# Attention loop of the macaron kernel: PSUM bank rotation for the scores and a new schedule for the query products

A Trainium2 kernel in raw Bass, reviewed for correctness before it was run.

## The reference

~~~python
import numpy as np
import jax
import jax.numpy as jnp
def _softmax(x, axis=-1):
    return jax.nn.softmax(x, axis=axis)
def _gelu(x):
    return jax.nn.gelu(x, approximate=True)
def _silu(x):
    return jax.nn.silu(x)
def _sigmoid(x):
    return jax.nn.sigmoid(x)
def _layernorm(x, axis=-1, eps=1e-05):
    m = jnp.mean(x, axis=axis, keepdims=True)
    v = jnp.var(x, axis=axis, keepdims=True)
    return (x - m) / jnp.sqrt(v + eps)
def _scatter_add(tgt, idx, src, axis=0):
    return tgt.at[idx].add(src)
def _segment_sum(src, seg, n):
    return jax.ops.segment_sum(src, seg, n)
kernel_name = 'mk_macaron_d1_jaxref_r8_b28879'
def setup_inputs(seed: int=0):
    np.random.seed(seed)
    _w = jnp.asarray
    def _L0_attn_setup():
        import jax, jax.numpy as jnp
        import numpy as np
        D_MODEL = 256
        D_HEAD = 128
        N_HEADS = 16
        D_LATENT = 64
        B = 2
        S = 256
        key = jax.random.key(seed)
        ks = jax.random.split(key, 6)
        sc = 0.02
        return {'x': jax.random.normal(ks[0], (B, S, D_MODEL), jnp.float32), 'W_down': jax.random.normal(ks[1], (D_LATENT, D_MODEL), jnp.float32) * sc, 'W_uk': jax.random.normal(ks[2], (N_HEADS * D_HEAD, D_LATENT), jnp.float32) * sc, 'W_uv': jax.random.normal(ks[3], (N_HEADS * D_HEAD, D_LATENT), jnp.float32) * sc, 'W_q': jax.random.normal(ks[4], (N_HEADS * D_HEAD, D_MODEL), jnp.float32) * sc, 'W_o': jax.random.normal(ks[5], (D_MODEL, N_HEADS * D_HEAD), jnp.float32) * sc}
    _L0_attn_in = _L0_attn_setup()
    def _L0_ffn_setup():
        import jax, jax.numpy as jnp
        import numpy as np
        import math
        NUM_EXPERTS = 12
        TOP_K = 2
        CAP_FACTOR = 1.25
        key = jax.random.key(seed)
        k0, k1, k2, k3, k4 = jax.random.split(key, 5)
        B, S, H, F = (4, 512, 256, 32)
        hidden_states = jax.random.normal(k0, (B, S, H), jnp.float32)
        gate_w = jax.random.normal(k1, (NUM_EXPERTS, H), jnp.float32) * 0.02
        w1 = jax.random.normal(k2, (NUM_EXPERTS, F, H), jnp.float32) * 0.02
        w2 = jax.random.normal(k3, (NUM_EXPERTS, H, F), jnp.float32) * 0.02
        w3 = jax.random.normal(k4, (NUM_EXPERTS, F, H), jnp.float32) * 0.02
        return dict(hidden_states=hidden_states, gate_w=gate_w, w1=w1, w2=w2, w3=w3)
    _L0_ffn_in = _L0_ffn_setup()
    _d = {'L0_attn_x': _L0_attn_in['x'], 'L0_attn_W_down': _L0_attn_in['W_down'], 'L0_attn_W_uk': _L0_attn_in['W_uk'], 'L0_attn_W_uv': _L0_attn_in['W_uv'], 'L0_attn_W_q': _L0_attn_in['W_q'], 'L0_attn_W_o': _L0_attn_in['W_o'], 'L0_ffn_gate_w': _L0_ffn_in['gate_w'], 'L0_ffn_w1': _L0_ffn_in['w1'], 'L0_ffn_w2': _L0_ffn_in['w2'], 'L0_ffn_w3': _L0_ffn_in['w3']}
    _x0 = _d['L0_attn_x']
    _d['L0_attn_x'] = jax.random.normal(jax.random.fold_in(jax.random.key(seed), 1), (2, 512, 256), dtype=_x0.dtype)
    del _x0
    return _d
def reference(L0_attn_x, L0_attn_W_down, L0_attn_W_uk, L0_attn_W_uv, L0_attn_W_q, L0_attn_W_o, L0_ffn_gate_w, L0_ffn_w1, L0_ffn_w2, L0_ffn_w3):
    def _L0_attn_ref(x, W_down, W_uk, W_uv, W_q, W_o):
        import jax, jax.numpy as jnp
        import numpy as np
        D_MODEL = 256
        D_HEAD = 128
        N_HEADS = 16
        D_LATENT = 64
        B = 2
        S = 256
        b, s, _ = x.shape
        h, dh = (N_HEADS, D_HEAD)
        latents = x @ W_down.T
        keys = latents @ W_uk.T
        values = latents @ W_uv.T
        q = (x @ W_q.T).reshape(b, s, h, dh).transpose(0, 2, 1, 3)
        k = keys.reshape(b, s, h, dh).transpose(0, 2, 1, 3)
        v = values.reshape(b, s, h, dh).transpose(0, 2, 1, 3)
        scores = jnp.einsum('bhqd,bhkd->bhqk', q, k) / jnp.sqrt(jnp.float32(dh))
        causal = jnp.tril(jnp.ones((s, s), dtype=bool))
        scores = jnp.where(causal, scores, -jnp.inf)
        attn = jax.nn.softmax(scores, axis=-1)
        ctx = jnp.einsum('bhqk,bhkd->bhqd', attn, v)
        ctx = ctx.transpose(0, 2, 1, 3).reshape(b, s, h * dh)
        return ctx @ W_o.T
    def _L0_ffn_ref(hidden_states, gate_w, w1, w2, w3):
        import jax, jax.numpy as jnp
        import numpy as np
        import math
        NUM_EXPERTS = 12
        TOP_K = 2
        CAP_FACTOR = 1.25
        B, S, H = hidden_states.shape
        T = B * S
        E = gate_w.shape[0]
        cap = math.ceil(T / E * CAP_FACTOR)
        x = hidden_states.reshape(T, H)
        logits = x @ gate_w.T
        probs = jax.nn.softmax(logits, axis=-1)
        rw, sel = jax.lax.top_k(probs, TOP_K)
        rw = rw / rw.sum(axis=-1, keepdims=True)
        ar_cap = jnp.arange(cap)
        ar_flat = jnp.arange(TOP_K * T, dtype=jnp.int32)
        def per_expert(e, we1, we2, we3):
            mask = sel.T == e
            fm = mask.ravel()
            pos = jnp.cumsum(fm) - 1
            slot_idx = jnp.where(fm & (pos < cap), pos, cap)
            buf = jnp.zeros(cap + 1, jnp.int32).at[slot_idx].set(ar_flat)
            flat = buf[:cap]
            valid = ar_cap < fm.sum()
            tok = flat % T
            slot = flat // T
            xs = x[tok]
            h = jax.nn.silu(xs @ we1.T * (xs @ we3.T)) @ we2.T
            w = jnp.where(valid, rw[tok, slot], 0.0)
            return (tok, h * w[:, None])
        toks, contribs = jax.vmap(per_expert)(jnp.arange(E), w1, w2, w3)
        out = jnp.zeros((T, H), x.dtype).at[toks.ravel()].add(contribs.reshape(-1, H))
        return out.reshape(B, S, H)
    x = L0_attn_x
    x = x + 0.5 * _L0_ffn_ref(_layernorm(x, axis=-1), L0_ffn_gate_w, L0_ffn_w1, L0_ffn_w2, L0_ffn_w3)
    x = x + _L0_attn_ref(_layernorm(x, axis=-1), L0_attn_W_down, L0_attn_W_uk, L0_attn_W_uv, L0_attn_W_q, L0_attn_W_o)
    x = x + 0.5 * _L0_ffn_ref(_layernorm(x, axis=-1), L0_ffn_gate_w, L0_ffn_w1, L0_ffn_w2, L0_ffn_w3)
    return x
_drawn_inputs = setup_inputs
def setup_inputs(seed=0):
    import zlib
    import numpy as np
    out = dict(_drawn_inputs(seed))
    spreads = {}
    factors = {'L0_attn_W_down': 7.206,
     'L0_attn_W_uk': 8.0,
     'L0_attn_W_uv': 6.324,
     'L0_attn_W_q': 8.0,
     'L0_attn_W_o': 6.436,
     'L0_ffn_gate_w': 8.0,
     'L0_ffn_w1': 8.0,
     'L0_ffn_w2': 8.0,
     'L0_ffn_w3': 8.0}
    for name, (base, spread) in spreads.items():
        noise = np.random.default_rng([zlib.crc32(name.encode()), seed]).standard_normal(out[name].shape)
        drawn = base * np.exp(spread * noise) if base else spread * noise
        out[name] = jnp.asarray(drawn.astype(out[name].dtype))
    for name, factor in factors.items():
        out[name] = (out[name] * factor).astype(out[name].dtype)
    return out
~~~

## The kernel before

This version passed the check below.

Parts that the change does not touch are left out, as marked.

~~~python
import concourse.bass as bass
from concourse import mybir
from contextlib import ExitStack
def bass_macaron_moe_mla_moe(
    nc: bass.Bass,
    x_in: bass.AP,
    W_down: bass.AP,
    W_uk: bass.AP,
    W_uv: bass.AP,
    W_q: bass.AP,
    W_o: bass.AP,
    gate_w: bass.AP,
    w1: bass.AP,
    w2: bass.AP,
    w3: bass.AP,
    out: bass.AP,
):
    F32 = mybir.dt.float32
    BF16 = mybir.dt.bfloat16
    FP16 = mybir.dt.float16
    I32 = mybir.dt.int32
    ALU = mybir.AluOpType
    ACT = mybir.ActivationFunctionType
    AX = mybir.AxisListType
    P = 128
    B, SEQ, D = x_in.shape
    T = B * SEQ
    NB = T // P
    SB = SEQ // P
    DC = D // P
    HALF = T // 2
    HB = HALF // P
    E, F, _ = w1.shape
    EF = E * F
    FC = EF // P
    EPC = P // F
    CAP = -(-T * 5 // (E * 4))
    LAT = W_down.shape[0]
    H = W_uk.shape[0] // P
    NP = H // 2
    SCALE = 1.0 / float(P) ** 0.5
    EPS = 1e-5
    HUGE = 1.5e38
    FAR = 3.4e38
    HEAD_UNITS = [[(0, 2, 0), (0, 0, 3 * P)], [(0, 3, 0)], [(0, 1, 0), (1, 1, 2 * P)],
                  [(1, 2, 0), (1, 0, 3 * P)], [(1, 3, 0)]]
    HU = len(HEAD_UNITS)
    UNITS = 2 * HU
    LAST_UNIT = [2, 4]
    SCORE_BANK = [0, 1, 7, 2, 0, 1, 2, 0, 1, 7]
    HELD_BY = [-3, -2, -1, -4, 0, 1, 3, 4, 5, None]
    Y_BANK = [0, 1, 2, 3, 4, 6, 0, 1]
    XT_BANK = [[6, 7], [4, 7]]
    M_BANK = [4, 5, 4, 5]
    N_BANK = [7, 6, 5, 3]
    LAT_BANK = [2, 1]
    FIRST_QUERY_BANK = [4, 0]
    OUT_BANK = [2, 0, 1, 7, 3, 2, 5, 4]
    x_d = x_in.rearrange("b s d -> (b s) d").rearrange("(n p) d -> p n d", p=P)
    out_d = out.rearrange("b s d -> (b s) d").rearrange("(n p) d -> p n d", p=P)
    ctx = ExitStack()
    with ctx:
        def sb(name, shape, dt):
            return ctx.enter_context(nc.sbuf_tensor(name, shape, dt))
        def sem(name):
            return ctx.enter_context(nc.semaphore(name))
# ... lines 67 to 74 left out
        X = sb("X", [P, NB, D], F32)
        xn = sb("xn", [P, NB, D], F32)
        xT = sb("xT", [P, DC, HALF], F32)
        xT_hi = sb("xT_hi", [P, DC, T], FP16)
        xT_lo = sb("xT_lo", [P, DC, T], FP16)
        st = sb("st", [P, NB, 6], F32)
        mv = sb("mv", [P, NB, 2], F32)
# ... lines 82 to 90 left out
        def within_cT(size, dt):
            at = taken[0]
            taken[0] += size * (2 if dt == F32 else 1)
            assert taken[0] <= NP * 2 * NB * P
            piece = cT_flat[:, at:taken[0]]
            return piece.bitcast(F32) if dt == F32 else piece
        hT_hi = within_cT(FC * T, BF16).rearrange("p (j t) -> p j t", j=FC)
        hT_lo = within_cT(FC * T, BF16).rearrange("p (j t) -> p j t", j=FC)
# ... lines 99 to 137 left out
        c_lo = ffn_buf[:, :, :].rearrange("p a n -> p (a n)").bitcast(BF16).rearrange("p (i n c) -> p i n c", i=NP, n=NB)
        Mq = [sb("Mq_hi", [P, DC, H, LAT], BF16), sb("Mq_lo", [P, DC, H, LAT], BF16)]
        Nv = [sb("Nv_hi", [P, NP, D], BF16), sb("Nv_lo", [P, NP, D], BF16)]
        latT_hi = sb("latT_hi", [P, T], BF16)
# ... lines 142 to 147 left out
        pT_lo = sb("pT_lo", [P, 2, SEQ], FP16)
        nmax = sb("nmax", [P, UNITS, 2], F32)
        rsum = sb("rsum", [P, B, SB], F32)
        craw = sb("craw", [P, B, SB, LAT + 1], F32)
        cst = sb("cst", [P, B, SB, LAT], F32)
        bank = [ctx.enter_context(nc.psum_tensor(f"bank{i}", [P, 512], F32)) for i in range(8)]
# ... lines 154 to 239 left out
        N_W = 2 * DC + 3
        GATE_AT = D + DC * LAT
        def turned_lat(part):
            return bank[6][:, :].bitcast(BF16).rearrange("p (n r l) -> p n r l", n=NB, r=2)[:, :, part, :]
        def tokens(t):
            return slice(t * HALF, (t + 1) * HALF)
        def blk(n):
# ... lines 247 to 250 left out
        def _(sp):
# ... lines 252 to 271 left out
            for i in range(NP):
                for t in range(2):
                    for part, ready in enumerate((u_hi, u_lo)):
                        sp.wait_ge(ready, i * 2 + (t + 1))
                        for side in range(2):
                            sp.dma_start(uc[LAT * part:LAT * (part + 1), i * 2 + side:i * 2 + side + 1, tokens(t)],
                                         stage[LAT * side:LAT * (side + 1), part:part + 1, tokens(t)]).then_inc(u_moved[t], 16)
                if i >= 2:
                    sp.wait_ge(clo_ready, B + 2 * B * (i - 1))
# ... lines 281 to 292 left out
        def _(pool):
# ... lines 294 to 376 left out
            def split_second_queries(i):
                pool.wait_ge(u_moved[1], i * 64)
                pool.wait_ge(u_taken, i)
                nc.gpsimd.tensor_copy(stage[:, 0, tokens(1)], u_raw[:, :]).then_inc(u_hi, 1)
                pool.wait_ge(u_hi, i * 2 + 2)
                nc.gpsimd.tensor_tensor(stage[:, 1, tokens(1)], u_raw[:, :], stage[:, 0, tokens(1)], ALU.subtract).then_inc(u_lo, 1)
            for i in range(NP - 1):
                split_second_queries(i + 1)
# ... lines 385 to 389 left out
        def _(act):
# ... lines 391 to 401 left out
            def split_xT(L, t):
                for c in range(DC):
                    act.wait_ge(xT_ps[2 * L], DC * t + c + 1)
                    nc.scalar.copy(xT_hi[:, c, tokens(t)], bank[XT_BANK[t][c]][:, :]).then_inc(xThi_ready[2 * L], 1)
                if t == 0:
                    for c in range(DC):
                        nc.scalar.copy(xT[:, c, :], bank[XT_BANK[0][c]][:, :]).then_inc(xT_32[L], 1)
            def ffn(L):
# ... lines 410 to 414 left out
                def silu(s):
                    t, j = divmod(s, FC)
                    act.wait_ge(z_ready[L], s + 1)
                    nc.scalar.activation(g[:, j, tokens(t)], g[:, j, tokens(t)], ACT.Silu).then_inc(silu_ready[L], 1)
                def split_h(s):
                    t, j = divmod(s, FC)
                    act.wait_ge(hw_ready[L], s + 1)
                    nc.scalar.copy(hT_hi[:, j, tokens(t)], g[:, j, tokens(t)]).then_inc(hThi_ready[L], 1)
                copy_h1(0)
                if L == 0:
# ... lines 425 to 463 left out
            def split_fold(k):
                act.wait_ge(m_ps, k + 1)
                hg, c = divmod(k, DC)
                nc.scalar.activation(Mq[0][:, c, 8 * hg:8 * hg + 8, :].rearrange("p h l -> p (h l)"), bank[M_BANK[k]][:, :],
                                     ACT.Copy, scale=SCALE).then_inc(m_hi, 1)
            def split_tokens(k):
                t, c = divmod(k, DC)
                act.wait_ge(xT_ps[1], k + 1)
                nc.scalar.copy(xT_hi[:, c, tokens(t)], bank[k][:, :]).then_inc(xThi_ready[1], 1)
            def split_W_q(half):
                heads = slice(H // 4 * half, H // 4 * (half + 1))
# ... lines 475 to 477 left out
            nc.scalar.activation(warm[:, :], ident[:, 0:1], ACT.Exp)
            act.wait_ge(woT_ready, 16 * 2 * DC)
            act.wait_ge(ld["wq"], 16)
            split_fold(1)
            for k in range(DC):
                split_tokens(k)
            split_W_q(0)
            def split_N(k):
                act.wait_ge(n_ps, k + 1)
                nc.scalar.copy(Nv[0][:, 2 * k:2 * k + 2, :].rearrange("p h d -> p (h d)"), bank[N_BANK[k]][:, :]).then_inc(n_hi, 1)
            def take_queries(i):
                act.wait_ge(u_lo, i * 2)
                act.wait_ge(u_ps, i * 2 + 2)
                nc.scalar.copy(u_raw[:, :], bank[7][:, :]).then_inc(u_taken, 1)
            def split_queries(i, t):
                if not isinstance(i, int):
                    act.wait_ge(u_moved[t], i * 64)
                act.wait_ge(u_ps, i * 2 + (t + 1))
                nc.scalar.copy(stage[:, 0, tokens(t)], bank[FIRST_QUERY_BANK[t] if isinstance(i, int) and i == 0 else 7][:, :]).then_inc(u_hi, 1)
            def exponent(i, j):
                u = j % UNITS
                act.wait_ge(max_ready, i * UNITS + (j + 1))
                for n, (b, q, at) in enumerate(HEAD_UNITS[u % HU]):
                    cols = slice(at, at + P * (q + 1))
                    last = nc.scalar.activation(prob[:, u % 2, cols], bank[SCORE_BANK[u]][:, cols], ACT.Exp,
                                                bias=nmax[:, u, n:n + 1], scale=-1.0)
                last.then_inc(prob_ready, 1)
            def split(i, j):
                act.wait_ge(pT_ps, i * UNITS + (j + 1))
                nc.scalar.copy(pT_hi[:, j % 2, :], bank[3 + j % 2][:, :]).then_inc(pThi_ready, 1)
            def take_second_context(i, side):
                src = bank[6][:, 0:SB * (LAT + 1)].rearrange("p (q l) -> p q l", q=SB)
                act.wait_ge(clo_ready, i * (2 * B) + (side * B + B))
                act.wait_ge(ctx_ps, i * (2 * B) + (side * B + B))
                nc.scalar.copy(craw[:, 1, :, :], src).then_inc(ctx_free, 1)
            def attention_step(i, j, queries=True):
                side, unit = divmod(j - 1, HU)
                if not beyond(i, j + 3):
                    exponent(i, j + 3)
                if j and unit == LAST_UNIT[1]:
                    take_second_context(i, side)
                if queries and j == 1:
                    split_queries(i + 1, 0)
                if queries and j == 3:
                    take_queries(i + 1)
                if not beyond(i, j + 2):
                    split(i, j + 2)
            def split_latents(t):
                act.wait_ge(lat_ps, t + 1)
                nc.scalar.copy(latT_hi[:, tokens(t)], bank[LAT_BANK[t]][:, :]).then_inc(lat_hi, 1)
            split_N(0)
            for k in range(DC, 2 * DC):
                split_tokens(k)
            split_N(1)
            split_W_q(1)
            act.wait_ge(ld["wuk"], 16)
            nc.scalar.copy(wuk_hl[0], wuk[:, H // 2:H, :]).then_inc(wq_hi, 1)
            split_N(2)
            split_queries(0, 0)
            split_latents(0)
            split_queries(0, 1)
            split_latents(1)
            split_N(3)
            split_fold(2)
            exponent(0, 0)
            exponent(0, 1)
            split_fold(3)
            split(0, 0)
            exponent(0, 2)
            split(0, 1)
            attention_step(0, 0)
            with act.Fori(0, NP - 1) as i:
                for j in range(1, UNITS + 1):
                    attention_step(i, j)
            for j in range(1, UNITS - 2):
                attention_step(NP - 1, j, queries=False)
            def split_last_context(b):
                act.wait_ge(ctx_free, (H - 1) * B + B + b + 1)
                nc.scalar.copy(c_hi[:, NP - 1, SB * b:SB * (b + 1), LAT:2 * LAT], cst[:, b, :, :]).then_inc(chi_last, 1)
            split_last_context(0)
            split_last_context(1)
            layernorm_std(2, 0)
            split_xT(1, 0)
            layernorm_std(2, 1)
            ffn(1)
        @block.vector
        def _(dve):
            steps = [0]
            def link(ins):
                steps[0] += 1
                ins.then_inc(dve_step, 1)
# ... lines 569 to 576 left out
            def statistics(k, n, waited):
                dve.wait_ge(x_added[k], waited)
                nc.vector.bn_stats(st[:, bass.ds(n, 1), :].rearrange("p a s -> p (a s)"),
                                   X[:, bass.ds(n, 1), :].rearrange("p a d -> p (a d)")).then_inc(st_ready, 1)
            def aggregate(i, t):
                half = range(HB * t, HB * (t + 1))
# ... lines 583 to 593 left out
            def split_xT(L):
                for c in range(DC):
                    dve.wait_ge(xThi_ready[2 * L], DC + c + 1)
                    nc.vector.tensor_tensor(xT_lo[:, c, tokens(1)], bank[XT_BANK[1][c]][:, :], xT_hi[:, c, tokens(1)],
                                            ALU.subtract).then_inc(xTlo_ready[2 * L], 1)
            def split_weights(ks):
# ... lines 600 to 613 left out
            def ffn(L):
                def product(s):
                    t, j = divmod(s, FC)
                    dve.wait_ge(h1_ready[L], s + 1)
                    nc.vector.tensor_tensor(g[:, j, tokens(t)], h1c[:, s % 2, :], bank[2 * (s % 2) + 1][:, :],
                                            ALU.mult).then_inc(z_ready[L], 1)
                def weigh(s):
                    t, j = divmod(s, FC)
                    dve.wait_ge(wexp_ps[L], s + 1)
                    dve.wait_ge(silu_ready[L], s + 1)
                    nc.vector.tensor_tensor(g[:, j, tokens(t)], g[:, j, tokens(t)], bank[5 + 2 * (s % 2)][:, :],
                                            ALU.mult).then_inc(hw_ready[L], 1)
                def split_h(s):
                    t, j = divmod(s, FC)
                    dve.wait_ge(hThi_ready[L], s + 1)
                    nc.vector.tensor_tensor(hT_lo[:, j, tokens(t)], g[:, j, tokens(t)], hT_hi[:, j, tokens(t)],
                                            ALU.subtract).then_inc(hTlo_dve[L], 1)
                product(0)
# ... lines 632 to 694 left out
            def split_fold(k):
                dve.wait_ge(m_hi, k + 1)
                hg, c = divmod(k, DC)
                hi, lo = (m[:, c, 8 * hg:8 * hg + 8, :].rearrange("p h l -> p (h l)") for m in Mq)
                nc.vector.scalar_tensor_tensor(out=lo, in0=bank[M_BANK[k]][:, :], scalar=SCALE, in1=hi,
                                               op0=ALU.mult, op1=ALU.subtract).then_inc(m_lo, 1)
            def split_tokens(k):
                t, c = divmod(k, DC)
                dve.wait_ge(xThi_ready[1], k + 1)
                nc.vector.tensor_tensor(xT_lo[:, c, tokens(t)], bank[k][:, :], xT_hi[:, c, tokens(t)],
                                        ALU.subtract).then_inc(xTlo_ready[1], 1)
            for k in range(2):
# ... lines 707 to 709 left out
            def split_N(k):
                dve.wait_ge(n_hi, k + 1)
                hi, lo = (m[:, 2 * k:2 * k + 2, :].rearrange("p h d -> p (h d)") for m in Nv)
                nc.vector.tensor_tensor(lo, bank[N_BANK[k]][:, :], hi, ALU.subtract).then_inc(n_lo, 1)
            def split_queries(i, t):
                dve.wait_ge(u_hi, i * 2 + (t + 1))
                nc.vector.tensor_tensor(stage[:, 1, tokens(t)], bank[FIRST_QUERY_BANK[t] if isinstance(i, int) and i == 0 else 7][:, :], stage[:, 0, tokens(t)],
                                        ALU.subtract).then_inc(u_lo, 1)
            def row_max(i, j):
                u = j % UNITS
                dve.wait_ge(const_step, 2)
                dve.wait_ge(s_ps, i * UNITS + (j + 1))
                parts = HEAD_UNITS[u % HU]
                src = bank[SCORE_BANK[u]]
                for n, (b, q, at) in enumerate(parts):
                    last = nc.vector.tensor_tensor_reduce(
# ... lines 726 to 728 left out
            def split(i, j):
                dve.wait_ge(pThi_ready, i * UNITS + (j + 1))
                nc.vector.tensor_tensor(pT_lo[:, j % 2, :], bank[3 + j % 2][:, :], pT_hi[:, j % 2, :],
                                        ALU.subtract).then_inc(pTlo_ready, 1)
            def take_context(i, side, b):
                src = bank[5 + b][:, 0:SB * (LAT + 1)].rearrange("p (q l) -> p q l", q=SB)
                dve.wait_ge(clo_ready, i * (2 * B) + (side * B + 1 + b))
                dve.wait_ge(ctx_ps, i * (2 * B) + (side * B + b + 1))
                nc.vector.tensor_copy(craw[:, b, :, :], src).then_inc(ctx_free, 1)
            def invert_sums(i, side):
                dve.wait_ge(ctx_free, i * (2 * B) + (side * B + 2 * B))
                nc.vector.reciprocal(rsum[:, :, :], craw[:, :, :, LAT]).then_inc(rsum_ready, B)
            def normalise_last(b):
                src = bank[5 + b][:, 0:SB * (LAT + 1)].rearrange("p (q l) -> p q l", q=SB)
                dve.wait_ge(clo_ready, (H - 1) * B + 1 + b)
                dve.wait_ge(ctx_ps, (H - 1) * B + b + 1)
                nc.vector.reciprocal(rsum[:, b, :], src[:, :, LAT]).then_inc(rsum_ready, 1)
                dve.wait_ge(rsum_ready, (H - 1) * B + b + 1)
                nc.vector.tensor_tensor(cst[:, b, :, :], src[:, :, 0:LAT],
                                        rsum[:, b, :].unsqueeze(2).to_broadcast([P, SB, LAT]), ALU.mult).then_inc(ctx_free, 1)
            def attention_step(i, j, queries=True):
                side, unit = divmod(j - 1, HU)
                if j and unit == LAST_UNIT[0]:
                    take_context(i, side, 0)
                if not beyond(i, j + 1):
                    split(i, j + 1)
                if not beyond(i, j + 4):
                    row_max(i, j + 4)
                if queries and j == 1:
                    split_queries(i + 1, 0)
                if j and unit == LAST_UNIT[-1]:
                    invert_sums(i, side)
            def split_latents(t):
                dve.wait_ge(lat_hi, t + 1)
                nc.vector.tensor_tensor(latT_lo[:, tokens(t)], bank[LAT_BANK[t]][:, :], latT_hi[:, tokens(t)],
                                        ALU.subtract).then_inc(lat_lo, 1)
            for k in range(2):
                split_N(k)
            split_queries(0, 0)
            split_N(2)
            split_latents(0)
            split_queries(0, 1)
            split_latents(1)
            split_N(3)
            split_fold(2)
            row_max(0, 0)
            row_max(0, 1)
            dve.wait_ge(lat_ps, 3)
            for part in range(2):
                last = nc.vector.tensor_copy(lat[:, :, part * (LAT + 1):part * (LAT + 1) + LAT], turned_lat(part))
            last.then_inc(lat_ready, 1)
            split_fold(3)
            row_max(0, 2)
            split(0, 0)
            row_max(0, 3)
            attention_step(0, 0)
            for i in range(NP - 1):
                for j in range(1, UNITS + 1):
                    attention_step(i, j)
            for j in range(1, UNITS - 2):
                attention_step(NP - 1, j, queries=False)
            def split_last_context(b):
                dve.wait_ge(chi_last, b + 1)
                hi, lo = (c[:, NP - 1, SB * b:SB * (b + 1), LAT:2 * LAT] for c in (c_hi, c_lo))
                nc.vector.tensor_tensor(lo, cst[:, b, :, :], hi, ALU.subtract).then_inc(clo_last, 1)
            def add_attention(n):
                dve.wait_ge(attn_ps, n + 1)
                nc.vector.tensor_tensor(X[:, n, :], X[:, n, :], bank[OUT_BANK[n]][:, 0:D], ALU.add).then_inc(x_added[1], 1)
            normalise_last(0)
            split(NP - 1, UNITS - 1)
            split_last_context(0)
            normalise_last(1)
            split_last_context(1)
            for n in range(NB):
                add_attention(n)
                statistics(1, n, n + 1)
# ... lines 805 to 813 left out
        def _(pe):
            mm = nc.tensor.matmul
            def split_product(dst, left, right, K, start=True, stop=True):
                terms = [(0, 0, k) for k in range(K)] + [(0, 1, k) for k in range(K)] + [(1, 0, k) for k in range(K)]
                for n, (a, b, k) in enumerate(terms):
                    last = mm(dst, left(k)[a], right(k)[b], start=start and n == 0, stop=stop and n == len(terms) - 1)
                return last
            def transpose_xn(i, t, banks):
# ... lines 822 to 841 left out
            def ffn(L):
                HIDDEN = [(0, n, w, k) for n in range(2) for w in range(2) for k in range(DC)]
                HI = len(HIDDEN)
                HIDDEN += [(1, n, 0, k) for n in range(2) for k in range(DC)]
                def hidden(s, first=0, until=len(HIDDEN)):
                    t, j = divmod(s, FC)
                    for m in range(first, until):
                        part, n, w, k = HIDDEN[m]
                        if m == 0:
                            pe.wait_ge(xThi_ready[2 * L], DC * (t + 1))
                            if s >= 2:
                                pe.wait_ge(z_ready[L], s - 1)
                        if L == 0 and s == 0 and m < HI and k == 0:
                            if (n, w) == (0, 0):
                                pe.wait_ge(w_lo, DC)
                            if n == 1:
                                pe.wait_ge((w_hi, w_lo)[w], 2 * DC)
                        if m == HI:
                            pe.wait_ge(xTlo_ready[2 * L], DC * (t + 1))
                        last = mm(bank[2 * (s % 2) + n][:, :], (w1T, w3T)[n][w][:, k, blk(j)],
                                  (xT_hi, xT_lo)[part][:, k, tokens(t)],
                                  start=(part == 0 and w == 0 and k == 0), stop=(part == 1 and k == DC - 1))
                    if until == len(HIDDEN):
                        last.then_inc(h_ps[L], 1)
                def spread(s):
                    t, j = divmod(s, FC)
                    if s >= 2:
                        pe.wait_ge(hw_ready[L], s - 1)
                    mm(bank[5 + 2 * (s % 2)][:, :], sel[:, j, :], wgtT[:, tokens(t)], start=True, stop=True).then_inc(wexp_ps[L], 1)
                def logits(n):
                    if n % HB == 0:
# ... lines 873 to 877 left out
                    parts = [gate_parts[:, c, :, :].rearrange("p r e -> p (r e)") for c in range(DC)]
                    mm(dst, xT_hi[:, 0, blk(n)], parts[0], start=True, stop=False)
                    for c in range(DC):
                        mm(dst[:, 0:2 * E], xT_lo[:, c, blk(n)], parts[c][:, 0:2 * E], start=False, stop=False)
                    for c in range(1, DC):
                        last = mm(dst, xT_hi[:, c, blk(n)], parts[c], start=False, stop=(c == DC - 1))
                    if n == NB - 1:
                        last.then_inc(lg_ps[L], 1)
# ... lines 886 to 892 left out
                FIRST, SECOND = (slice(k * NB * E, (k + 1) * NB * E) for k in range(2))
                def rank_within(k, start, stop):
# ... lines 895 to 898 left out
                    for n in range(1, NB):
                        last = mm(dst[:, n * E:NB * E], onesb[:, :], picks[:, 0:(NB - n) * E], start=False, stop=stop and n == NB - 1)
                    return last
                def positions_of_first():
                    pe.wait_ge(chosen_ready[L], 1)
                    blank = wgt_hl[:, 0:3, P // 2:P]
                    mm(bank[5][:, 0:2 * NB * E].rearrange("p (n c) -> p n c", n=3), tri[:, :], blank, start=True, stop=False)
                    rank_within(0, False, False)
                    for n in range(NB):
                        mm(bank[5][:, SECOND].rearrange("p (n e) -> p n e", n=NB), onesb[:, :],
                           chosen[:, 0, n, :].unsqueeze(1).to_broadcast([P, NB, E]), start=False, stop=False)
                def positions():
                    rank_within(1, False, True).then_inc(pos_ps[L], 1)
                def transpose_weights():
                    pe.wait_ge(wgt_ready[L], 1)
# ... lines 914 to 941 left out
                for n in range(NB):
# ... lines 943 to 950 left out
                    for part, wparts in ((0, (0, 1)), (1, (0,))):
# ... lines 952 to 954 left out
                        for w in wparts:
                            for k in range(FC):
                                last = mm(bank[Y_BANK[n]][:, 0:D], (hT_hi, hT_lo)[part][:, k, blk(n)], w2T[w][:, k, :],
                                          start=(part == 0 and w == 0 and k == 0), stop=(part == 1 and k == FC - 1))
                    last.then_inc(y_ps[L], 1)
            pe.wait_ge(ones_ready, 1)
            for _ in range(12):
                mm(bank[7][:, :], onesb[:, :], onesb[:, :].unsqueeze(1).to_broadcast([P, 512 // P, P]), start=True, stop=True)
            pe.wait_ge(const_step, 2)
            for n, (wn, key) in enumerate(((w1n, "w1"), (w3n, "w3"))):
# ... lines 965 to 973 left out
            def fold_W_q(k):
                hg, c = divmod(k, DC)
                if hg == 0 and M_BANK[k] in Y_BANK:
                    pe.wait_ge(x_added[0], Y_BANK.index(M_BANK[k]) + 1)
                for h in range(8):
                    dst = bank[M_BANK[k]][:, LAT * h:LAT * (h + 1)]
                    if hg == 0:
                        last = mm(dst, wq[:, h, blk(c)], wuk[:, h, :], start=True, stop=True)
                    else:
                        last = split_product(dst, lambda _: [w[:, h, blk(c)] for w in wq_hl], lambda _: [w[:, h, :] for w in wuk_hl], 1)
                last.then_inc(m_ps, 1)
            for k in range(2):
                fold_W_q(k)
            pe.wait_ge(x_added[0], NB)
            def fold_W_o(k):
                for h in range(4):
                    side = h % 2
                    last = split_product(bank[N_BANK[k]][LAT * side:LAT * (side + 1), D * (h // 2):D * (h // 2 + 1)],
                                         lambda _: [w[:, 4 * k + h, :] for w in wuv_hl],
                                         lambda _: [w[:, 4 * k + h, :] for w in woT], 1)
                last.then_inc(n_ps, 1)
            def queries(i, t):
                first = isinstance(i, int) and i == 0
                if not first:
                    pe.wait_ge(u_lo, i * 2 + t)
                split_product(bank[FIRST_QUERY_BANK[t] if first else 7][:, :],
                              lambda k: [m[:, k, bass.ds(i * 2, 2), :].rearrange("p h l -> p (h l)") for m in Mq],
                              lambda k: [xT_hi[:, k, tokens(t)], xT_lo[:, k, tokens(t)]], DC).then_inc(u_ps, 1)
            def scores(i, j):
                u = j % UNITS
                first_use = {0: 0, 2: 1}
                if u in first_use:
                    pe.wait_ge(u_moved[first_use[u]], i * 64 + 64 * (j // UNITS + 1))
                if HELD_BY[u] is None:
                    if not (isinstance(i, int) and i == NP - 1):
                        pe.wait_ge(u_taken, i + 1)
                else:
                    held = HELD_BY[u] + j - u
                    if not (isinstance(i, int) and i * UNITS + held < 0):
                        pe.wait_ge(prob_ready, i * UNITS + (held + 1))
                dst = bank[SCORE_BANK[u]]
                for n, (b, q, at) in enumerate(HEAD_UNITS[u % HU]):
                    cols = slice(at, at + P * (q + 1))
                    keys = slice(SEQ * b, SEQ * b + P * (q + 1))
                    queries_of = uc[:, i * 2 + j // HU, SEQ * b + P * q:SEQ * b + P * (q + 1)]
                    mm(dst[:, cols], queries_of, latT_hi[:, keys], start=True, stop=False)
                    last = mm(dst[:, cols], queries_of, latT_lo[:, keys], start=False, stop=True)
                last.then_inc(s_ps, 1)
            def transposes(i, j):
                pe.wait_ge(prob_ready, i * UNITS + (j + 1))
                if not (isinstance(i, int) and i == 0 and j < 2):
                    pe.wait_ge(pTlo_ready, i * UNITS + (j - 1))
                for k in range(SB):
                    last = nc.tensor.transpose(bank[3 + j % 2][:, blk(k)], prob[:, j % 2, blk(k)], ident[:, :])
                last.then_inc(pT_ps, 1)
            def context(i, j):
                unit = j % HU
                if unit == 0 or unit == 2:
                    pe.wait_ge(ctx_free, i * (2 * B) + (j // HU * B + unit // 2 + 1))
                pe.wait_ge(pTlo_ready, i * UNITS + (j + 1))
                for b, q, at in HEAD_UNITS[unit]:
                    dst = bank[5 + b][:, q * (LAT + 1):(q + 1) * (LAT + 1)]
                    for k in range(q + 1):
                        n = SB * b + k
                        p_hi, p_lo = (p[:, j % 2, at + P * k:at + P * (k + 1)] for p in (pT_hi, pT_lo))
                        mm(dst, p_hi, lat[:, n, 0:LAT + 1], start=(k == 0), stop=False)
                        mm(dst[:, 0:LAT], p_hi, lat[:, n, LAT + 1:2 * LAT + 1], start=False, stop=False)
                        last = mm(dst, p_lo, lat[:, n, 0:LAT + 1], start=False, stop=(k == q))
                if unit in LAST_UNIT:
                    last.then_inc(ctx_ps, 1)
            def attention_step(i, j, with_queries=True):
                if with_queries and j in (1, 3):
                    queries(i + 1, j // 2)
                if not beyond(i, j + 4):
                    scores(i, j + 4)
                context(i, j)
                if not beyond(i, j + 2):
                    transposes(i, j + 2)
            pe.wait_ge(wuv_lo, 1)
            pe.wait_ge(woT_ready, 16 * 2 * DC)
            def latents(t):
                split_product(bank[LAT_BANK[t]][:, :],
                              lambda k: [w[:, k, :, :].rearrange("p r l -> p (r l)") for w in wdT],
                              lambda k: [xT_hi[:, k, tokens(t)], xT_lo[:, k, tokens(t)]], DC).then_inc(lat_ps, 1)
            fold_W_o(0)
            transpose_xn(1, 0, [0, 1])
            fold_W_o(1)
            transpose_xn(1, 1, [2, 3])
            pe.wait_ge(m_lo, 2)
            fold_W_o(2)
            pe.wait_ge(xTlo_ready[1], DC)
            queries(0, 0)
            pe.wait_ge(xTlo_ready[1], 2 * DC)
            latents(0)
            queries(0, 1)
            latents(1)
            fold_W_o(3)
            pe.wait_ge(wq_lo, 1)
            pe.wait_ge(u_lo, 1)
            fold_W_q(2)
            pe.wait_ge(n_lo, 2)
            pe.wait_ge(lat_lo, 2)
            for n in range(NB):
                for part, latT in enumerate((latT_hi, latT_lo)):
                    last = nc.tensor.transpose(turned_lat(part)[:, n, :], latT[0:LAT, blk(n)], identb[0:LAT, 0:LAT])
            last.then_inc(lat_ps, 1)
            pe.wait_ge(u_lo, 2)
            for j in range(2):
                scores(0, j)
            pe.wait_ge(n_lo, 3)
            fold_W_q(3)
            pe.wait_ge(n_lo, 4)
            transposes(0, 0)
            scores(0, 2)
            pe.wait_ge(m_lo, 3)
            transposes(0, 1)
            scores(0, 3)
            pe.wait_ge(lat_ready, 1)
            pe.wait_ge(m_lo, 4)
            attention_step(0, 0)
            with pe.Fori(0, NP - 1) as i:
                for j in range(1, UNITS + 1):
                    attention_step(i, j)
            TERMS = [(0, 0), (0, 1), (1, 0)]
            def project(n, first, until):
                for i in range(first, until):
                    for part, w in TERMS:
                        last = mm(bank[OUT_BANK[n]][:, 0:D], cT[:, i, part, n, :], Nv[w][:, i, :],
                                  start=(i == 0 and (part, w) == TERMS[0]), stop=(i == NP - 1 and (part, w) == TERMS[-1]))
                if until == NP:
                    last.then_inc(attn_ps, 1)
            ahead = {UNITS - 4: (0, 2), UNITS - 3: (2, 3), UNITS - 2: (3, 4), UNITS - 1: (4, NP - 2)}
            for j in range(1, UNITS):
                if j == min(ahead):
                    pe.wait_ge(cT_early, 16 * 2 * (NP - 2))
                if j in ahead:
                    project(0, *ahead[j])
                attention_step(NP - 1, j, with_queries=False)
            for n in range(1, HB):
                project(n, 0, NP - 2)
            pe.wait_ge(cT_mid, 16 * 2)
            pe.wait_ge(cT_last[0], 16 * 2)
            for n in range(HB):
                project(n, NP - 2, NP)
            pe.wait_ge(cT_last[1], 16 * 2)
            for n in range(HB, NB):
                if n == NB - 1:
                    transpose_xn(2, 0, XT_BANK[0])
                if n == HB + 1:
                    pe.wait_ge(x_added[1], 1)
                project(n, 0, NP)
            pe.wait_ge(x_added[1], NB - 1)
            ffn(1)
_INS = ['L0_attn_x', 'L0_attn_W_down', 'L0_attn_W_uk', 'L0_attn_W_uv', 'L0_attn_W_q', 'L0_attn_W_o',
        'L0_ffn_gate_w', 'L0_ffn_w1', 'L0_ffn_w2', 'L0_ffn_w3']
_OUTS = [((2, 512, 256), 'float32')]
def kernel(**inputs):
    import numpy as _np
    import concourse.bacc as _bacc
    from concourse import mybir as _mybir
    from concourse.bass_utils import run_bass_kernel_spmd as _run
    nc = _bacc.Bacc("TRN2", target_bir_lowering=False, num_devices=1)
    arrays, args = {}, []
    for name in _INS:
        a = _np.ascontiguousarray(inputs[name])
        arrays[f"in_{name}_dram"] = a
        args.append(nc.dram_tensor(f"in_{name}_dram", a.shape, _mybir.dt.from_np(a.dtype), kind="ExternalInput").ap())
    for i, (shape, dtype) in enumerate(_OUTS):
        dt = _mybir.dt.from_np(_np.dtype(dtype))
        args.append(nc.dram_tensor(f"out_{i}_dram", shape, dt, kind="ExternalOutput").ap())
# ... lines 1144 to 1148 left out
~~~

## The change

The change keeps bank 7 for the query products and the score of unit 9, and rotates all other scores through banks 0, 1 and 2. The first half of a head pair's queries is computed two pairs ahead, in steps 7 to 9, and the second half in steps 1 to 3. Each product is cut into three pieces so that the tensor engine can fit them between scores and contexts instead of stalling on one long block. The trip for pair `NP - 2` is peeled from the scalar and tensor loops, because there is no pair `NP` whose first half it would compute.

~~~diff
--- before.py
+++ after.py
@@ -46,10 +46,11 @@
                   [(1, 2, 0), (1, 0, 3 * P)], [(1, 3, 0)]]
     HU = len(HEAD_UNITS)
     UNITS = 2 * HU
     LAST_UNIT = [2, 4]
-    SCORE_BANK = [0, 1, 7, 2, 0, 1, 2, 0, 1, 7]
-    HELD_BY = [-3, -2, -1, -4, 0, 1, 3, 4, 5, None]
+    SCORE_BANK = [0, 1, 2, 0, 1, 2, 0, 1, 2, 7]
+    HELD_BY = [-4, -3, -2, 0, 1, 2, 3, 4, 5, None]
+    QUERY_STEPS = [[7, 8, 9], [1, 2, 3]]
     Y_BANK = [0, 1, 2, 3, 4, 6, 0, 1]
     XT_BANK = [[6, 7], [4, 7]]
     M_BANK = [4, 5, 4, 5]
     N_BANK = [7, 6, 5, 3]
@@ -489,9 +490,9 @@
                 act.wait_ge(u_lo, i * 2)
                 act.wait_ge(u_ps, i * 2 + 2)
                 nc.scalar.copy(u_raw[:, :], bank[7][:, :]).then_inc(u_taken, 1)
             def split_queries(i, t):
-                if not isinstance(i, int):
+                if not (isinstance(i, int) and i == 0):
                     act.wait_ge(u_moved[t], i * 64)
                 act.wait_ge(u_ps, i * 2 + (t + 1))
                 nc.scalar.copy(stage[:, 0, tokens(t)], bank[FIRST_QUERY_BANK[t] if isinstance(i, int) and i == 0 else 7][:, :]).then_inc(u_hi, 1)
             def exponent(i, j):
@@ -509,17 +510,17 @@
                 src = bank[6][:, 0:SB * (LAT + 1)].rearrange("p (q l) -> p q l", q=SB)
                 act.wait_ge(clo_ready, i * (2 * B) + (side * B + B))
                 act.wait_ge(ctx_ps, i * (2 * B) + (side * B + B))
                 nc.scalar.copy(craw[:, 1, :, :], src).then_inc(ctx_free, 1)
-            def attention_step(i, j, queries=True):
+            def attention_step(i, j, queries=True, following=True):
                 side, unit = divmod(j - 1, HU)
                 if not beyond(i, j + 3):
                     exponent(i, j + 3)
                 if j and unit == LAST_UNIT[1]:
                     take_second_context(i, side)
-                if queries and j == 1:
-                    split_queries(i + 1, 0)
-                if queries and j == 3:
+                if following and j == QUERY_STEPS[0][-1]:
+                    split_queries(i + 2, 0)
+                if queries and j == QUERY_STEPS[1][-1]:
                     take_queries(i + 1)
                 if not beyond(i, j + 2):
                     split(i, j + 2)
             def split_latents(t):
@@ -544,14 +545,17 @@
             split_fold(3)
             split(0, 0)
             exponent(0, 2)
             split(0, 1)
+            split_queries(1, 0)
             attention_step(0, 0)
-            with act.Fori(0, NP - 1) as i:
+            with act.Fori(0, NP - 2) as i:
                 for j in range(1, UNITS + 1):
                     attention_step(i, j)
+            for j in range(1, UNITS + 1):
+                attention_step(NP - 2, j, following=False)
             for j in range(1, UNITS - 2):
-                attention_step(NP - 1, j, queries=False)
+                attention_step(NP - 1, j, queries=False, following=False)
             def split_last_context(b):
                 act.wait_ge(ctx_free, (H - 1) * B + B + b + 1)
                 nc.scalar.copy(c_hi[:, NP - 1, SB * b:SB * (b + 1), LAT:2 * LAT], cst[:, b, :, :]).then_inc(chi_last, 1)
             split_last_context(0)
@@ -745,18 +749,18 @@
                 nc.vector.reciprocal(rsum[:, b, :], src[:, :, LAT]).then_inc(rsum_ready, 1)
                 dve.wait_ge(rsum_ready, (H - 1) * B + b + 1)
                 nc.vector.tensor_tensor(cst[:, b, :, :], src[:, :, 0:LAT],
                                         rsum[:, b, :].unsqueeze(2).to_broadcast([P, SB, LAT]), ALU.mult).then_inc(ctx_free, 1)
-            def attention_step(i, j, queries=True):
+            def attention_step(i, j, queries=True, following=True):
                 side, unit = divmod(j - 1, HU)
                 if j and unit == LAST_UNIT[0]:
                     take_context(i, side, 0)
                 if not beyond(i, j + 1):
                     split(i, j + 1)
                 if not beyond(i, j + 4):
                     row_max(i, j + 4)
-                if queries and j == 1:
-                    split_queries(i + 1, 0)
+                if following and j == QUERY_STEPS[0][-1]:
+                    split_queries(i + 2, 0)
                 if j and unit == LAST_UNIT[-1]:
                     invert_sums(i, side)
             def split_latents(t):
                 dve.wait_ge(lat_hi, t + 1)
@@ -780,14 +784,15 @@
             split_fold(3)
             row_max(0, 2)
             split(0, 0)
             row_max(0, 3)
+            split_queries(1, 0)
             attention_step(0, 0)
             for i in range(NP - 1):
                 for j in range(1, UNITS + 1):
-                    attention_step(i, j)
+                    attention_step(i, j, following=i + 2 < NP)
             for j in range(1, UNITS - 2):
-                attention_step(NP - 1, j, queries=False)
+                attention_step(NP - 1, j, queries=False, following=False)
             def split_last_context(b):
                 dve.wait_ge(chi_last, b + 1)
                 hi, lo = (c[:, NP - 1, SB * b:SB * (b + 1), LAT:2 * LAT] for c in (c_hi, c_lo))
                 nc.vector.tensor_tensor(lo, cst[:, b, :, :], hi, ALU.subtract).then_inc(clo_last, 1)
@@ -994,12 +999,23 @@
                 last.then_inc(n_ps, 1)
             def queries(i, t):
                 first = isinstance(i, int) and i == 0
                 if not first:
-                    pe.wait_ge(u_lo, i * 2 + t)
+                    pe.wait_ge(n_lo, 4)
                 split_product(bank[FIRST_QUERY_BANK[t] if first else 7][:, :],
                               lambda k: [m[:, k, bass.ds(i * 2, 2), :].rearrange("p h l -> p (h l)") for m in Mq],
                               lambda k: [xT_hi[:, k, tokens(t)], xT_lo[:, k, tokens(t)]], DC).then_inc(u_ps, 1)
+            def query_piece(i, t, piece):
+                if t:
+                    pe.wait_ge(u_lo, i * 2 + 1)
+                elif piece == 0:
+                    pe.wait_ge(prob_ready, (i - 1) * UNITS)
+                m, x = ((0, 0), (0, 1), (1, 0))[piece]
+                for k in range(DC):
+                    last = mm(bank[7][:, :], Mq[m][:, k, bass.ds(i * 2, 2), :].rearrange("p h l -> p (h l)"),
+                              (xT_hi, xT_lo)[x][:, k, tokens(t)], start=(piece == 0 and k == 0), stop=(piece == 2 and k == DC - 1))
+                if piece == 2:
+                    last.then_inc(u_ps, 1)
             def scores(i, j):
                 u = j % UNITS
                 first_use = {0: 0, 2: 1}
                 if u in first_use:
@@ -1040,13 +1056,15 @@
                         mm(dst[:, 0:LAT], p_hi, lat[:, n, LAT + 1:2 * LAT + 1], start=False, stop=False)
                         last = mm(dst, p_lo, lat[:, n, 0:LAT + 1], start=False, stop=(k == q))
                 if unit in LAST_UNIT:
                     last.then_inc(ctx_ps, 1)
-            def attention_step(i, j, with_queries=True):
-                if with_queries and j in (1, 3):
-                    queries(i + 1, j // 2)
+            def attention_step(i, j, with_queries=True, following=True):
                 if not beyond(i, j + 4):
                     scores(i, j + 4)
+                if following and j in QUERY_STEPS[0]:
+                    query_piece(i + 2, 0, QUERY_STEPS[0].index(j))
+                if with_queries and j in QUERY_STEPS[1]:
+                    query_piece(i + 1, 1, QUERY_STEPS[1].index(j))
                 context(i, j)
                 if not beyond(i, j + 2):
                     transposes(i, j + 2)
             pe.wait_ge(wuv_lo, 1)
@@ -1089,12 +1107,15 @@
             transposes(0, 1)
             scores(0, 3)
             pe.wait_ge(lat_ready, 1)
             pe.wait_ge(m_lo, 4)
+            queries(1, 0)
             attention_step(0, 0)
-            with pe.Fori(0, NP - 1) as i:
+            with pe.Fori(0, NP - 2) as i:
                 for j in range(1, UNITS + 1):
                     attention_step(i, j)
+            for j in range(1, UNITS + 1):
+                attention_step(NP - 2, j, following=False)
             TERMS = [(0, 0), (0, 1), (1, 0)]
             def project(n, first, until):
                 for i in range(first, until):
                     for part, w in TERMS:
@@ -1107,9 +1128,9 @@
                 if j == min(ahead):
                     pe.wait_ge(cT_early, 16 * 2 * (NP - 2))
                 if j in ahead:
                     project(0, *ahead[j])
-                attention_step(NP - 1, j, with_queries=False)
+                attention_step(NP - 1, j, with_queries=False, following=False)
             for n in range(1, HB):
                 project(n, 0, NP - 2)
             pe.wait_ge(cT_mid, 16 * 2)
             pe.wait_ge(cT_last[0], 16 * 2)
~~~

## The check

The check is the build for the chip, then a run in the instruction-level simulator with its race detector on. The run must end, and the outputs must be finite and agree with the reference within bounds. The ways it can end:

A. it passes
B. a data race: two accesses to the same memory (SBUF, PSUM or DRAM) that nothing orders, a PSUM bank conflict among them
C. a semaphore race: a wait that different increments can meet, or an increment or clear that is not ordered with a wait and can change what the wait sees
D. deadlock or hang: instructions wait on each other for ever, whether the build finds the cycle, the simulator stops, or the run times out
E. NaN or inf turns up in an output or on the way
F. wrong values: finite, but they differ from the reference by more than the check allows
G. a read of memory that was never written or still holds another tile's data, or an access out of bounds
H. the build refuses the kernel: no space, an operand or instruction that the hardware rules do not allow, or a check of the builder such as low-precision accumulation
I. the chip stops the program with an error

## The review, before the run

Constants: NP = 8, UNITS = 10, HU = 5. PE issues `scores(i, j+4)`, `context(i, j)` and `transposes(i, j+2)` at step j. ACT issues `exponent(i, j+3)` and DVE issues `row_max(i, j+4)`.

**Score rotation inside the loop.** Banks 0, 1 and 2 hold units 0/3/6, 1/4/7 and 2/5/8. `HELD_BY` gives -4, -3, -2 (units 6, 7, 8 of the previous pair), then 0 to 5. Each entry names the previous tenant, and `prob_ready` follows both `row_max` and the exponent. At the start, `scores(0, 2)` enters bank 2 after `lat_lo >= 2`, and `scores(0, 3)` enters bank 0 after `prob_ready >= 1`. Both are safe.

**Bank 7.**
- `queries(1, 0)` follows `n_lo >= 4`, so `N_BANK[0]` has been read.
- Second-half pieces wait for `u_lo >= 2i+3`, which follows DVE's read of the first half.
- Unit 9 waits for `u_taken >= i+1`.
- The next first half waits for `prob_ready >= 10(i+1)`, which is exponent (i, 9).
- The accumulation group left open across steps shares its bank with nothing.

All are safe.

**`u_hi`, `u_lo`, `u_ps`.** The order stays (i,0), (i,1), (i+1,0). The old wait of PE on `u_lo` is gone, so DVE's increment for (i+2, 0) could seem able to pass Pool's for (i+1, 1). It cannot. `scores(i, 12)` at step 8 waits for `u_moved[1] >= 64(i+2)`. SP reaches that only after `u_lo >= 2i+4`, and the last query piece comes at step 9. `u_ps` is 3 after the prologue, then 4 and 5 in trip 0, which matches `i*2 + (t+1)`.

**`stage`.** ACT's wait on `u_moved[t] >= 64i` now also covers `split_queries(1, 0)`. Safe.

**Deadlock.** PE at step 7 needs exponent (i, 9), which needs only PE work through step 5. `take_queries` at step 3 comes before unit 9 at step 5. The peeled pair 6 does steps 1 to 3 and skips 7 to 9, so `u_taken` ends at 7. No cycle was found.

**Numerics and shapes.** The pieces use the same three hi/lo terms as `split_product`. The head index `(i+2)*2` ends at 14. Safe.

**The tail, least trusted.** `OUT_BANK = [2, 0, 1, 7, 3, 2, 5, 4]` is unchanged, and `ahead` starts `project(0, 0, 2)` into bank 2 before step 6 of pair 7. Under the old rotation the last score in bank 2 was unit 6. At step 5 PE had passed `transposes(7, 7)`, which waits for `prob_ready >= 78`, so the bank was free.

Now `SCORE_BANK[8]` is 2. PE writes unit 8 at step 4. DVE reads it in `row_max(7, 8)` and ACT reads it in `exponent(7, 8)`, which brings `prob_ready` to 79. The waits of PE between that write and the projection, leaving out the lower ones on `prob_ready` and `pTlo_ready` later in step 4, are:
- `scores(7, 9)`: none, since i is NP-1.
- `context(7, 5)`: `ctx_free >= 31` and `pTlo_ready >= 76`. The first comes from DVE step 3. The second comes from `split(7, 5)`, which precedes `row_max(7, 8)`.
- `transposes(7, 7)`: `prob_ready >= 78` and `pTlo_ready >= 76`.
- `cT_early >= 192`: transfers of pairs 0 to 5, long finished.

None implies 79. The first wait for 79 is in `transposes(7, 8)`, after the projection has been issued.

The bytes also overlap. Unit 8 covers columns 0 to 511, and `project` writes columns 0 to 255 with `start=True`. TensorE's write is therefore unordered with ACT's read and DVE's read of the same bank and partitions. The Trainium skill's page "PSUM — Partial Sum Buffer" says such an overlap is not arbitrated and raises a collision. Damaged scores would also follow, but the race detector should report first. Starting the projection in bank 0, last used by unit 6, would keep the old guarantee.

Banks for n = 1 to 3 are written after the step loop, past `prob_ready >= 80`, and are safe.

Chances: A 4%, B 87%, C 3%, D 2%, E 0.5%, F 2%, G 0.5%, H 0.7%, I 0.3%.

Forecast: B

## The result

The version failed with a data race.

~~~text
PsumBankConflict: PSUM bank conflict (core 0): PE WRITE(bank2) and the earlier DVE WRITE(bank2) both use PSUM bank 2, partitions 0-31, and nothing orders them: the earlier instruction is DVE instruction #493 and engine PE is only synchronized with DVE instructions through #490. Two engines may not access one 2048-byte PSUM bank within the same 32-partition quadrant at the same time, reads included and whether or not their bytes overlap (here partitions 0-127 on DVE and 0-127 on PE): the bank is one single-ported RAM per partition and the hardware does not arbitrate. On trn2 the NEFF runs to completion and NRT reports TRAINIUM_NC_ERROR_TYPE_PSUM_COLLISION (NRT_EXEC_COMPLETED_WITH_ERR, code 1004), a colliding read can return corrupted data and a colliding Activation or DVE write is mostly dropped; measured for every pairing of a PE write, an Activation read or write and a DVE read or write in one block, clean across quadrants and across banks. Order the two with a semaphore wait, or put them on different banks. (neuron-cc's scheduler fences such pairs, in a pass concourse does not run; Tile serializes the accesses to each PSUM bank.)
Prior Instruction I-1714 : DVE TENSOR_TENSOR_REDUCE_ADD_MIN out=[dt.float32@bank2_set+384:[[512, 128], [1, 128]], dt.float32@nmax_set+17:[[20, 128], [1, 1]]] in=[dt.float32@bank2_set+384:[[512, 128], [1, 128]], dt.bfloat16@maskneg_set+384:[[512, 128], [1, 128]], 340000000000000000000000000000000000000, -1] isa_opcode=174 verify=True op_name=TENSOR_TENSOR_REDUCE_ADD_MIN rd1_en=True subdim=0 shape=CustomDveShape.TTSS imm2=0.0 row=1 perf_max=0 stateful=False 
Current Instruction I-3291 :  PE Matmult wait:S[cT_early]>=192 out=[dt.float32@bank2_set:[[512, 128], [1, 256]]] in=[dt.bfloat16@Nv_hi_set:[[2048, 128], [1, 256]], dt.bfloat16@cT_set:[[16384, 128], [1, 128]]] start_tensor_calc=True stop_tensor_calc=False tile_size=(128, 128) tile_position=(0, 0) 
~~~

## The repair

A later version passed the same check. Against the failing version:

~~~diff
--- before.py
+++ after.py
@@ -50,19 +50,19 @@
     SCORE_BANK = [0, 1, 2, 0, 1, 2, 0, 1, 2, 7]
     HELD_BY = [-4, -3, -2, 0, 1, 2, 3, 4, 5, None]
     QUERY_STEPS = [[7, 8, 9], [1, 2, 3]]
     Y_BANK = [0, 1, 2, 3, 4, 6, 0, 1]
     XT_BANK = [[6, 7], [4, 7]]
     M_BANK = [4, 5, 4, 5]
     N_BANK = [7, 6, 5, 3]
     LAT_BANK = [2, 1]
     FIRST_QUERY_BANK = [4, 0]
-    OUT_BANK = [2, 0, 1, 7, 3, 2, 5, 4]
+    OUT_BANK = [0, 1, 2, 7, 3, 0, 5, 4]
     x_d = x_in.rearrange("b s d -> (b s) d").rearrange("(n p) d -> p n d", p=P)
     out_d = out.rearrange("b s d -> (b s) d").rearrange("(n p) d -> p n d", p=P)
     ctx = ExitStack()
     with ctx:
         def sb(name, shape, dt):
             return ctx.enter_context(nc.sbuf_tensor(name, shape, dt))
         def sem(name):
             return ctx.enter_context(nc.semaphore(name))
         ident = sb("ident", [P, P], F32)
~~~

## Why

**The fault.** The change moves the last scores of each pair but leaves the output projection's banks as they were.

The new line `SCORE_BANK = [0, 1, 2, 0, 1, 2, 0, 1, 2, 7]` puts unit 8 in bank 2. The unchanged line `OUT_BANK = [2, 0, 1, 7, 3, 2, 5, 4]` starts the projection for token block 0 in bank 2. `ahead` issues that `project(0, 0, 2)` before step 6 of the last pair.

**Reading the message.** The current instruction waits for `S[cT_early]>=192`, and 16 * 2 * (NP - 2) = 192. It multiplies `cT_set` by `Nv_hi_set` into columns 0 to 255 of bank 2, with `start_tensor_calc=True`. That is the first matmul of `project(0, 0, 2)`.

The prior instruction uses `nmax_set+17`. `nmax` is `[P, UNITS, 2]`, so 17 is unit 8, second part. That part is `(1, 0, 3 * P)`, which is 128 columns from 384, as printed. It is the end of `row_max` for unit 8. It belongs to pair 7: the unit 8 of any earlier pair is covered by the wait on `prob_ready` for unit 2 of the next pair (`HELD_BY[2]` is -2).

**Why nothing orders them.** PE writes unit 8 at step 4. Apart from the projection's own wait for `cT_early` 192, which does not cover unit 8, its last ties to the other engines before the projection come at step 5:
- `context(7, 5)` waits for `ctx_free` 31 and `pTlo_ready` 76.
- `transposes(7, 7)` waits for `prob_ready` 78 and `pTlo_ready` 76.

`pTlo_ready` 76 is DVE's `split(7, 5)`. DVE issues `row_max(7, 8)` after it, within the same step. `prob_ready` 79, which would cover unit 8, is first awaited in `transposes(7, 8)`, and PE issues that after the projection. This fits "engine PE is only synchronized with DVE instructions through #490" against #493.

Before the change, the last score in bank 2 was unit 6, which needs `prob_ready` 77. The wait for 78 covered it.

**The repair.** Only `OUT_BANK` changes, to `[0, 1, 2, 7, 3, 0, 5, 4]`.
- Entry 0 removes the reported conflict. The last score in bank 0 is unit 6, and `prob_ready` 78 implies that it has been read. The same wait covers ACT's read in `exponent`, so this is a cure and not a silenced check.
- Entry 5 leaves bank 2, which block 2 now uses, and follows entry 0. Before block 5, the only add that PE has waited for is that of block 0 (`x_added[1]` 1). Of the banks of blocks 0 to 4, block 5 may therefore reuse only that of block 0.
- Entries 1 and 2 give up bank 0 and take banks 1 and 2. Both are written after the step loop, when `transposes(7, 9)` has already waited for `prob_ready` 80. `[0, 2, 1, 7, 3, 0, 5, 4]` should serve as well (not run).

The query pieces, `HELD_BY`, the waits on `u_moved` and the peeled trips are untouched by the repair, and they passed with it.

**Not settled.** ACT's `exponent(7, 8)` was equally unordered with the projection, but the tool stopped at the DVE pair. What each of #490 to #492 is cannot be counted from the printed lines. The wrong values that the overlap would have produced were never seen.

## On a chip

It can do harm on a chip. The tool's message and the Trainium skill's page "PSUM — Partial Sum Buffer" both say that a TensorE write meeting a VectorE access in one bank and quadrant raises a collision that ends in status 1004, with wrong reads and VectorE writes mostly dropped. By the code, a projection that ran early would also overwrite unit 8's scores in columns 0 to 255; whether the two would meet in time on a real run is not shown.

## The review in hindsight

The forecast was right, and the tool's pair is the one the review worked out. The deciding step was to leave the changed loop and ask what else uses the re-assigned banks: "Now `SCORE_BANK[8]` is 2." It then listed the waits of PE from step 5 up to the projection and found that "None implies 79."

Two points fall short. The review speaks of "DVE's read", while the tool shows that `row_max` also writes back into bank 2; the operands of that instruction are among the lines left out. The reported access lies in columns 384 to 511, apart from the projection's 0 to 255, so the bank rule decided here and the byte overlap that the review added was not needed.

The suggested cure, "Starting the projection in bank 0", is entry 0 of the repair but is incomplete alone. Block 1 already sat in bank 0. If block 1 or 2 moves to bank 2 in exchange, block 5 cannot stay there, because its wait, `pe.wait_ge(x_added[1], 1)`, covers only the add of block 0. Both show in `OUT_BANK` and the projection loop.

## What to carry to other kernels

When a change re-assigns PSUM banks inside a loop, list for every bank its last tenant in the loop and its first user after or beside the loop, in tables the change does not touch as well. Then name the semaphore value that frees the last tenant, and find the wait that reaches it before the new user is issued. Count by bank and quadrant, since disjoint columns do not help. When such a table is repaired, check any later reuse whose single wait assumes which earlier user held the bank.
